# A change to a kernel

A Trainium2 kernel in Tile. Each change is traced through the code before it is run; then its result is given, and at the end why.

## The inputs

From the reference program:

~~~python
kernel_name = 'mk_xattn_ffn_d1_seqx_r4_a1f975'
~~~

The reference program's inputs, by name, type and shape:

~~~text
x: float32 [4, 512, 512]
ctx_1024: float32 [4, 512, 256]
L0_xattn_Wq: float32 [512, 512]
L0_xattn_bq: float32 [512]
L0_xattn_Wk: float32 [256, 512]
L0_xattn_bk: float32 [512]
L0_xattn_Wv: float32 [256, 512]
L0_xattn_bv: float32 [512]
L0_xattn_Wkv_dca: float32 [256, 1024]
L0_xattn_bkv_dca: float32 [1024]
L0_xattn_qn_w: float32 [32]
L0_xattn_qn_b: float32 [32]
L0_xattn_kn_w: float32 [32]
L0_xattn_kn_b: float32 [32]
L0_xattn_kn_dca_w: float32 [32]
L0_xattn_kn_dca_b: float32 [32]
L0_xattn_Wo: float32 [512, 512]
L0_xattn_bo: float32 [512]
L0_ffn_gate_w: float32 [64, 512]
L0_ffn_w_gate: float32 [64, 352, 512]
L0_ffn_w_up: float32 [64, 352, 512]
L0_ffn_w_down: float32 [64, 512, 352]
L0_ffn_sh_gate: float32 [704, 512]
L0_ffn_sh_up: float32 [704, 512]
L0_ffn_sh_down: float32 [512, 704]
~~~

## The kernel

This version passes the check below. Lines that stand in the diff are not repeated here, as marked.

~~~python
from contextlib import ExitStack
import concourse.bass as bass
import concourse.tile as tile
from concourse import mybir
from concourse.masks import make_identity, make_upper_triangular
from concourse._compat import with_exitstack
F32 = mybir.dt.float32
I32 = mybir.dt.int32
U32 = mybir.dt.uint32
AF = mybir.ActivationFunctionType
ALU = mybir.AluOpType
AX = mybir.AxisListType
P = 128
B, S, D = 4, 512, 512
SC, KD = 512, 256
DCA = 16
SM = SC - DCA
H, HD = 16, 32
NT = B * S // P
TB = S // P
NC = D // P
E, F, TOPK = 64, 352, 6
# ... lines 23 to 29 stand in the diff
SCALE = HD ** -0.5
LN_EPS, QK_EPS = 1e-5, 1e-6
WIDTHS = (160, 192, 224, 256, CAP)
BEFORE = 2
FAR = float(1 << 20)
@with_exitstack
def xattn_moe_kernel(ctx, tc, a, out):
    nc = tc.nc
    const = ctx.enter_context(tc.tile_pool(name="const", bufs=1))
    keep = ctx.enter_context(tc.tile_pool(name="keep", bufs=1))
    dram = ctx.enter_context(tc.tile_pool(name="dram", bufs=1, space=bass.MemoryType.DRAM))
    h2_d = dram.tile([B * S, D], F32, name="h2_d")
# ... lines 42 to 49 stand in the diff
    make_upper_triangular(nc, before, val=1.0, diag=False)
    ones = const.tile([P, P], F32, name="ones")
    nc.gpsimd.memset(ones, 1.0)
    mhalf = const.tile([P, H], F32, name="mhalf")
# ... lines 54 to 62 stand in the diff
    zero_i = const.tile([P, NCOL], I32, name="zero_i")
    nc.gpsimd.memset(zero_i, 0)
    nc.gpsimd.dma_start(list_d.rearrange("(p c) o -> p (c o)", p=P), zero_i)
    slot_get = keep.tile([P, NT, TOPK], I32, name="slot_get")
    top_w = keep.tile([P, NT, TOPK], F32, name="top_w")
    taken = keep.tile([P, E], F32, name="taken")
    nc.gpsimd.memset(taken, 0.0)
    def rstd_of(pool, var, n, eps, tag):
        ve = pool.tile([P, n], F32, tag=tag + "_ve", name=tag + "_ve")
        nc.vector.tensor_scalar(ve, var, eps, None, ALU.add)
        r = pool.tile([P, n], F32, tag=tag + "_r", name=tag + "_r")
        nc.gpsimd.tensor_tensor(r, ve, mhalf[:, :n], ALU.pow)
        return r
    def layernorm(pool, dst, src, tag):
        st = pool.tile([P, 6], F32, tag=tag + "_st", name=tag + "_st")
        nc.vector.bn_stats(st, src)
        mv = pool.tile([P, 2], F32, tag=tag + "_mv", name=tag + "_mv")
        nc.vector.bn_aggr(mv, st)
        r = rstd_of(pool, mv[:, 1:2], 1, LN_EPS, tag)
        nc.vector.tensor_scalar(dst, src, mv[:, 0:1], r, ALU.subtract, ALU.mult)
    with ExitStack() as att:
        wts = att.enter_context(tc.tile_pool(name="wts", bufs=1))
        kvp = att.enter_context(tc.tile_pool(name="kvp", bufs=2))
# ... lines 86 to 268 stand in the diff
            nc.vector.max_index(ti, top, ex)
            tf = small.tile([P, 8], F32, tag="r_tf", name="r_tf")
            nc.vector.tensor_copy(tf, ti)
            hot = w2.tile([P, TOPK, E], F32, tag="r_hot", name="r_hot")
            nc.vector.tensor_tensor(hot, expert_id.unsqueeze(1).to_broadcast([P, TOPK, E]),
# ... lines 274 to 301 stand in the diff
            has = small.tile([P, TOPK], F32, tag="r_has", name="r_has")
            nc.vector.tensor_scalar(has, slot, float(NSLOT), rw, ALU.is_lt, ALU.mult)
            nc.vector.tensor_tensor(top_w[:, t, :], top[:, :TOPK], has, ALU.mult)
            yield
            for k in range(TOPK):
                nc.gpsimd.indirect_dma_start(
                    out=list_d[:, :],
                    out_offset=bass.IndirectOffsetOnAxis(ap=put[:, k:k + 1], axis=0),
                    in_=token_id[:, t:t + 1], in_offset=None,
# ... lines 311 to 317 stand in the diff
            left = []
            for g in gens:
                try:
                    next(g)
                    left.append(g)
                except StopIteration:
                    pass
# ... lines 325 to 379 stand in the diff
    ewp = ctx.enter_context(tc.tile_pool(name="ewp", bufs=2))
    m2 = ctx.enter_context(tc.tile_pool(name="m2", bufs=2))
    cgp = ctx.enter_context(tc.tile_pool(name="cgp", bufs=6))
    psum = ctx.enter_context(tc.tile_pool(name="psum", bufs=1, space=bass.MemoryType.PSUM))
    banks = {n: [psum.tile([P, 512], F32, name=f"{n}{i}") for i in range(2)] for n in ("tx", "pg", "pu", "pd")}
    turn = dict.fromkeys(banks, 0)
    def bank(name):
        turn[name] ^= 1
        return banks[name][turn[name]]
    sgT = swp.tile([P, NC, FS], F32, name="sgT")
    suT = swp.tile([P, NC, FS], F32, name="suT")
    sdT = swp.tile([P, len(FSC), D], F32, name="sdT")
    nc.sync.dma_start(sgT, a["sh_gateT"].rearrange("(c p) n -> p c n", p=P))
    nc.sync.dma_start(suT, a["sh_upT"].rearrange("(c p) n -> p c n", p=P))
# ... lines 394 to 401 stand in the diff
        for dst, w in ((pg, wg), (pu, wu)):
            for c in range(NC):
                nc.tensor.matmul(dst[:fn, :n], w[:, c, f0:f0 + fn], xT[:, c, :],
                                 start=c == 0, stop=c == NC - 1)
        sg = m2.tile([P, 512], F32, tag="sg", name="sg")
        nc.scalar.activation(sg[:fn, :n], pg[:fn, :n], AF.Silu)
        nc.vector.tensor_tensor(hid[:fn, fc, :n], sg[:fn, :n], pu[:fn, :n], ALU.mult)
    def down(hid, chunks, wd, m):
        pd = bank("pd")
        for fc, (f0, fn) in enumerate(chunks):
            nc.tensor.matmul(pd, hid[:fn, fc, m * P:(m + 1) * P], wd[:fn, fc, :],
                             start=fc == 0, stop=fc == len(chunks) - 1)
        return pd
    def shared(b):
        hin = m2.tile([P, TB, D], F32, tag="hin", name="hin", bufs=1)
        nc.sync.dma_start(hin, h2_d[b * S:(b + 1) * S, :].rearrange("(m p) n -> p m n", p=P))
        yield
        xT = m2.tile([P, NC, S], F32, tag="sxT", name="sxT", bufs=1)
        for d in range(NC):
            tp = bank("tx")
            for m in range(TB):
                nc.tensor.transpose(tp[:, m * P:(m + 1) * P], hin[:, m, d * P:(d + 1) * P], ident)
            nc.vector.tensor_copy(xT[:, d, :], tp)
        hid = m2.tile([P, len(FSC), 512], F32, tag="hid", name="hid", bufs=1)
        for fc, (f0, fn) in enumerate(FSC):
            yield
            swiglu(hid, fc, f0, fn, sgT, suT, xT, S)
        for m in range(TB):
            yield
            pd = down(hid, FSC, sdT, m)
            t = b * TB + m
            nc.vector.tensor_tensor(acc[:, t, :], pd, acc[:, t, :], ALU.add)
    def weights(e):
        wg = ewp.tile([P, NC, F], F32, tag="wg", name="wg")
        nc.sync.dma_start(wg, a["w_gate"][e])
        wu = ewp.tile([P, NC, F], F32, tag="wu", name="wu")
        nc.sync.dma_start(wu, a["w_up"][e])
        wd = ewp.tile([P, len(FC), D], F32, tag="wd", name="wd")
        nf = F // P
# ... lines 441 to 455 stand in the diff
            x = m2.tile([P, D], F32, tag=f"xg{c}", name=f"xg{c}")
            nc.gpsimd.indirect_dma_start(
                out=x[:, :], out_offset=None, in_=h2_d[:, :],
                in_offset=bass.IndirectOffsetOnAxis(ap=lists[:, e * CT + c:e * CT + c + 1], axis=0))
            xg.append(x)
        return xg
    PE = mybir.EngineType.PE
    def where_full(c, kind, work):
        if c * P < WIDTHS[-2]:
            work()
        else:
            with tc.If(kind >= len(WIDTHS) - 1):
                work()
    def by_width(kind, work, lo=0, hi=len(WIDTHS)):
        if hi - lo == 1:
            work(WIDTHS[lo])
            return
        mid = (lo + hi) // 2
        with tc.If(kind < mid) as cmp:
            by_width(kind, work, lo, mid)
        with cmp.Else():
            by_width(kind, work, mid, hi)
    def turned_tokens(xg, kind):
        xT = m2.tile([P, NC, CAP], F32, tag="xT", name="xT")
        for c in range(CT):
            tp = bank("tx").rearrange("p (d n) -> p d n", d=NC)
            def turn():
                for d in range(NC):
                    nc.tensor.transpose(tp[:, d, :], xg[c][:, d * P:(d + 1) * P], ident)
            where_full(c, kind, turn)
            nc.vector.tensor_copy(xT[:, :, c * P:(c + 1) * P], tp)
        return xT
    def gate_up(hid, fc, f0, fn, wg, wu, xT, kind):
        pg = bank("pg")
        pu = bank("pu")
        def both(n):
            for dst, w in ((pg, wg), (pu, wu)):
                for c in range(NC):
                    nc.tensor.matmul(dst[:fn, :n], w[:, c, f0:f0 + fn], xT[:, c, :n],
                                     start=c == 0, stop=c == NC - 1)
        by_width(kind, both)
        sg = m2.tile([P, 512], F32, tag="sg", name="sg")
        nc.scalar.activation(sg[:fn, :CAP], pg[:fn, :CAP], AF.Silu)
        nc.vector.tensor_tensor(hid[:fn, fc, :CAP], sg[:fn, :CAP], pu[:fn, :CAP], ALU.mult)
    held = weights(0)
# ... lines 501 to 506 stand in the diff
    xg = {e: tokens(e) for e in range(2)}
    xT = turned_tokens(xg.pop(0), kinds[0])
    for e in range(E):
        (wg, wu, wd), xT_e = held, xT
        if e + 1 < E:
            held = weights(e + 1)
        if e + 2 < E:
            xg[e + 2] = tokens(e + 2)
        hid = m2.tile([P, len(FC), CAP], F32, tag="ehid", name="ehid")
        for fc, (f0, fn) in enumerate(FC):
            gate_up(hid, fc, f0, fn, wg, wu, xT_e, kinds[e])
        if e + 1 < E:
            xT = turned_tokens(xg.pop(e + 1), kinds[e + 1])
        eo = m2.tile([P, CT, D], F32, tag="eo", name="eo")
        for m in range(CT):
            pd = bank("pd")
            def project():
                for fc, (f0, fn) in enumerate(FC):
                    nc.tensor.matmul(pd, hid[:fn, fc, m * P:(m + 1) * P], wd[:fn, fc, :],
# ... lines 526 to 532 stand in the diff
                g = cgp.tile([P, D], F32, tag="g", name="g")
                nc.gpsimd.indirect_dma_start(
                    out=g[:, :], out_offset=None, in_=eo_d[:, :],
                    in_offset=bass.IndirectOffsetOnAxis(ap=slot_get[:, t, k:k + 1], axis=0))
                nc.vector.scalar_tensor_tensor(acc[:, t, :], g, top_w[:, t, k:k + 1], acc[:, t, :],
                                               ALU.mult, ALU.add)
                if k == TOPK - 1:
                    nc.sync.dma_start(out[t * P:(t + 1) * P, :], acc[:, t, :])
                yield
    early = combine(range(BEFORE * TB))
    for b in range(BEFORE, B):
        for n, _ in enumerate(shared(b)):
            for _ in range(4):
                next(early, None)
    for _ in early:
        pass
    for _ in combine(range(BEFORE * TB, NT)):
        pass
def kernel(**inputs):
    import numpy as np
    import concourse.bacc as bacc
# ... lines 554 to 579 stand in the diff
        v = np.ascontiguousarray(v)
        arrays[f"in_{n}"] = v
        aps[n] = nc.dram_tensor(f"in_{n}", v.shape, mybir.dt.from_np(v.dtype), kind="ExternalInput").ap()
    out = nc.dram_tensor("out", (B * S, D), F32, kind="ExternalOutput").ap()
    with tile.TileContext(nc) as tc:
        xattn_moe_kernel(tc, aps, out)
    r = run_bass_kernel_spmd(nc, [arrays], core_ids=[0])
    return r.results[0]["out"].reshape(B, S, D)
~~~

## The check

Each version is built for the chip and then run in the instruction-level simulator with its race detector on. The run must end, and the outputs must be finite and agree with the reference within bounds. A version can fail by a data race, a semaphore race, a deadlock, NaN or inf, wrong values, a read of memory that it has not written, or a refusal by the build. The simulator fills memory that was never written with NaN and refuses most reads of bytes that still belong to an earlier tile. Tile gives a tile its slot at its first write; tiles of one tag take their slots in the order in which the code first writes them, while other ready work may be reordered; a deadlock over slots is found when the kernel is built. The race detector takes semaphore waits and drains, with what follows from them, as order. Queue order serves between TensorE's matmuls and transposes, except in the row-tile case below; on another engine it does not order a compute instruction's write after an earlier compute instruction's read, whatever the distance. It also counts as data races, when nothing orders them, two engines on one PSUM bank and 32-partition quadrant, reads included; two matmuls from different row tiles of one tiling mode into one bank and quadrant; and two Pool instructions in which different Q7 cores both read or both write the same 16 partitions, the cores being counted from each operand's start partition. A wait on an engine's compute instruction covers its earlier compute instructions. Most reads of SBUF or PSUM bytes last written under another tensor's name are refused, padding included.

## Change 1, to the kernel above

~~~diff
--- before.py
+++ after.py
@@ -23,7 +23,7 @@
 CAP = 2 * ((B * S * TOPK + E - 1) // E)
 CT = CAP // P
 NCOL = E * CT
-NSLOT = P * NCOL
+NSLOT = E * CAP
 FS = 704
 FC = [(0, 128), (128, 128), (256, 96)]
 FSC = [(i * P, min(P, FS - i * P)) for i in range((FS + P - 1) // P)]
@@ -42,8 +42,7 @@
     list_d = dram.tile([NSLOT, 1], I32, name="list_d")
     eo_d = dram.tile([NSLOT, D], F32, name="eo_d")
     acc = keep.tile([P, NT, D], F32, name="acc")
-    for t in range(TB):
-        nc.sync.dma_start(acc[:, t, :], a["x"][t * P:(t + 1) * P, :])
+    nc.sync.dma_start(acc[:, 0, :], a["x"][0:P, :])
     ident = const.tile([P, P], F32, name="ident")
     make_identity(nc, ident)
     before = const.tile([P, P], F32, name="before")
@@ -54,9 +53,6 @@
     nc.gpsimd.memset(mhalf, -0.5)
     expert_id = const.tile([P, E], F32, name="expert_id")
     nc.gpsimd.iota(expert_id, pattern=[[1, E]], base=0, channel_multiplier=0,
-                   allow_small_or_imprecise_dtypes=True)
-    slot0 = const.tile([P, E], F32, name="slot0")
-    nc.gpsimd.iota(slot0, pattern=[[CT, E]], base=0, channel_multiplier=0,
                    allow_small_or_imprecise_dtypes=True)
     token_id = const.tile([P, NT], I32, name="token_id")
     nc.gpsimd.iota(token_id, pattern=[[P, NT]], base=0, channel_multiplier=1)
@@ -86,183 +82,217 @@
         w2 = att.enter_context(tc.tile_pool(name="w2", bufs=2))
         small = att.enter_context(tc.tile_pool(name="small", bufs=4))
         ps_s = att.enter_context(tc.tile_pool(name="ps_s", bufs=2, space=bass.MemoryType.PSUM))
-        ps_t = att.enter_context(tc.tile_pool(name="ps_t", bufs=2, space=bass.MemoryType.PSUM))
+        ps_x = att.enter_context(tc.tile_pool(name="ps_x", bufs=3, space=bass.MemoryType.PSUM))
         ps_c = att.enter_context(tc.tile_pool(name="ps_c", bufs=1, space=bass.MemoryType.PSUM))
-        ps_m = att.enter_context(tc.tile_pool(name="ps_m", bufs=1, space=bass.MemoryType.PSUM))
         wq = wts.tile([P, NC, D], F32, name="wq")
-        wkv = wts.tile([P, KD // P, 2 * D], F32, name="wkv")
-        wdca = wts.tile([P, KD // P, 2 * D], F32, name="wdca")
+        wk = wts.tile([P, KD // P, D], F32, name="wk")
+        wv = wts.tile([P, KD // P, D], F32, name="wv")
+        wkd = wts.tile([P, KD // P, D], F32, name="wkd")
+        wvd = wts.tile([P, KD // P, D], F32, name="wvd")
         wo = wts.tile([P, NC, D], F32, name="wo")
         gate = wts.tile([P, NC, E], F32, name="gate")
-        bq = wts.tile([P, D], F32, name="bq")
-        bo = wts.tile([P, D], F32, name="bo")
-        bkv = wts.tile([P, 2 * D], F32, name="bkv")
-        btail = wts.tile([P, 2 * D], F32, name="btail")
-        lnp = wts.tile([P, 6, HD], F32, name="lnp")
-        nc.sync.dma_start(wkv, a["wkv"].rearrange("(c p) n -> p c n", p=P))
-        nc.sync.dma_start(bkv, a["bkv"].partition_broadcast(P))
-        nc.scalar.dma_start(wdca, a["wdca"].rearrange("(c p) n -> p c n", p=P))
-        tail = SM % P
-        nc.scalar.dma_start(btail[:tail, :], a["bkv"].partition_broadcast(tail))
-        nc.scalar.dma_start(btail[tail:, :], a["bdca"].partition_broadcast(P - tail))
-        for i, n in enumerate(("qn_w", "qn_b", "kn_w", "kn_b")):
-            nc.scalar.dma_start(lnp[:, i, :], a[n].partition_broadcast(P))
-        for i, (n, m) in enumerate((("kn_w", "kn_dca_w"), ("kn_b", "kn_dca_b"))):
-            nc.scalar.dma_start(lnp[:tail, 4 + i, :], a[n].partition_broadcast(tail))
-            nc.scalar.dma_start(lnp[tail:, 4 + i, :], a[m].partition_broadcast(P - tail))
-        nc.sync.dma_start(wq, a["wq"].rearrange("(c p) n -> p c n", p=P))
-        nc.sync.dma_start(bq, a["bq"].partition_broadcast(P))
-        nc.sync.dma_start(wo, a["wo"].rearrange("(c p) n -> p c n", p=P))
-        nc.sync.dma_start(bo, a["bo"].partition_broadcast(P))
-        nc.sync.dma_start(gate, a["gate_wT"].rearrange("(c p) n -> p c n", p=P))
-        lnq = wts.tile([P, 2, HD], F32, name="lnq")
-        nc.vector.tensor_scalar(lnq, lnp[:, 0:2, :], SCALE, None, ALU.mult)
-        def transposed(dst, src, n):
-            tp = ps_t.tile([P, n, P], F32, tag="tp", name="tp")
+        rows = {n: wts.tile([P, 1, D], F32, name=n) for n in ("bq", "bk", "bv", "bkd", "bvd", "bo")}
+        lnp = wts.tile([P, 6], F32, name="lnp")
+        yd = wts.tile([B * DCA, KD], F32, name="yd")
+        ys = {}
+        def load_y(b):
+            for i in range(SC // P):
+                ys[b, i] = w2.tile([P, KD], F32, tag="y", name="y", bufs=5)
+                nc.sync.dma_start(ys[b, i], a["ctx"][b * SC + i * P:b * SC + (i + 1) * P, :])
+        def load_w(eng, dst, n):
+            eng.dma_start(dst, a[n].rearrange("(c p) n -> p c n", p=P))
+        def load_row(eng, n):
+            eng.dma_start(rows[n][:, 0, :], a[n].partition_broadcast(P))
+        load_w(nc.scalar, wk, "wk")
+        load_row(nc.scalar, "bk")
+        load_y(0)
+        load_w(nc.scalar, wq, "wq")
+        load_row(nc.scalar, "bq")
+        load_w(nc.sync, wv, "wv")
+        load_row(nc.sync, "bv")
+        nc.sync.dma_start(lnp, a["lnp"])
+        for b in range(B):
+            nc.sync.dma_start(yd[b * DCA:(b + 1) * DCA, :], a["ctx"][b * SC + SM:(b + 1) * SC, :])
+        load_w(nc.sync, wkd, "wkd")
+        load_row(nc.sync, "bkd")
+        load_w(nc.sync, wvd, "wvd")
+        load_row(nc.sync, "bvd")
+        load_row(nc.sync, "bo")
+        for t in range(1, TB):
+            nc.sync.dma_start(acc[:, t, :], a["x"][t * P:(t + 1) * P, :])
+        load_w(nc.sync, wo, "wo")
+        load_w(nc.sync, gate, "gate_wT")
+        def centred(w, n):
+            v = w.rearrange("p c (h d) -> p (c h) d", d=HD)
+            m = small.tile([P, NC * H], F32, tag="ce", name="ce")[:, :n * H]
+            nc.vector.tensor_reduce(m, v, AX.X, ALU.add)
+            nc.vector.tensor_scalar(m, m, -1.0 / HD, None, ALU.mult)
+            nc.vector.tensor_tensor(v, v, m.unsqueeze(2).to_broadcast([P, n * H, HD]), ALU.add)
+        for n, w in (("bk", wk), ("bq", wq)):
+            centred(w, w.shape[1])
+            centred(rows[n], 1)
+        nc.vector.tensor_scalar(lnp[:, 0:2], lnp[:, 0:2], SCALE, None, ALU.mult)
+        def bank():
+            return ps_x.tile([P, 512], F32, tag="x", name="x")
+        def transposes(src, n, m=P):
+            tp = bank().rearrange("p (c n) -> p c n", n=P)
             for c in range(n):
-                nc.tensor.transpose(tp[:, c, :], src[:, c * P:(c + 1) * P], ident)
-            nc.scalar.copy(dst, tp)
-        def head_norm(dst, src, w, b):
-            def heads(v):
-                return v.unsqueeze(2).to_broadcast([P, H, HD])
-            def lanes(v):
-                return v.unsqueeze(1).to_broadcast([P, H, HD])
-            mean = small.tile([P, H], F32, tag="hn_mean", name="hn_mean")
-            nc.vector.tensor_reduce(mean, src, AX.X, ALU.add)
-            nc.vector.tensor_scalar(mean, mean, 1.0 / HD, None, ALU.mult)
-            cen = w2.tile([P, H, HD], F32, tag="hn_cen", name="hn_cen")
-            nc.vector.tensor_tensor(cen, src, heads(mean), ALU.subtract)
-            sq = w2.tile([P, H, HD], F32, tag="hn_sq", name="hn_sq")
-            nc.gpsimd.tensor_tensor(sq, cen, cen, ALU.mult)
+                nc.tensor.transpose(tp[:, c, :m], src[:, c * P:(c + 1) * P], ident[:m, :m])
+            return tp[:, :n, :m]
+        def head_norm(dst, ps, bias, j, m=P):
+            cen = w2.tile([P, D], F32, tag="hn_cen", name="hn_cen")
+            nc.vector.tensor_tensor(cen[:m], ps[:m], bias[:m, 0, :], ALU.add)
+            sq = w2.tile([P, D], F32, tag="hn_sq", name="hn_sq")
+            nc.gpsimd.tensor_tensor(sq[:m], cen[:m], cen[:m], ALU.mult)
             yield
             var = small.tile([P, H], F32, tag="hn_var", name="hn_var")
-            nc.vector.tensor_reduce(var, sq, AX.X, ALU.add)
-            nc.vector.tensor_scalar(var, var, 1.0 / HD, None, ALU.mult)
-            r = rstd_of(small, var, H, QK_EPS, "hn")
-            yield
-            nc.vector.tensor_tensor(sq, cen, heads(r), ALU.mult)
-            nc.gpsimd.tensor_tensor(cen, sq, lanes(w), ALU.mult)
-            nc.gpsimd.tensor_tensor(dst, cen, lanes(b), ALU.add)
-            yield
+            nc.vector.tensor_reduce(var[:m], sq[:m].rearrange("p (h d) -> p h d", h=H), AX.X, ALU.add)
+            nc.vector.tensor_scalar(var[:m], var[:m], 1.0 / HD, QK_EPS, ALU.mult, ALU.add)
+            r = small.tile([P, H], F32, tag="hn_r", name="hn_r")
+            nc.gpsimd.tensor_tensor(r[:m], var[:m], mhalf[:m], ALU.pow)
+            yield
+            nc.gpsimd.tensor_tensor(sq[:m].rearrange("p (h d) -> p h d", h=H),
+                                    cen[:m].rearrange("p (h d) -> p h d", h=H),
+                                    r[:m].unsqueeze(2).to_broadcast([m, H, HD]), ALU.mult)
+            yield
+            tp = transposes(sq[:m], NC, m)
+            nc.scalar.activation(dst, tp, AF.Identity, bias=lnp[:, j + 1:j + 2], scale=lnp[:, j:j + 1])
+        def project(ps, lT, w, m=P):
+            n = w.shape[1]
+            for c in range(n):
+                nc.tensor.matmul(ps[:m], lT[:, c, :], w[:, c, :], start=c == 0, stop=c == n - 1)
+        vd = wts.tile([B * DCA, D], F32, name="vd")
+        kTd = wts.tile([P, B, NC, NC * DCA], F32, name="kTd")
+        nc.gpsimd.memset(kTd, 0.0)
+        def tails():
+            m = B * DCA
+            centred(wkd, KD // P)
+            centred(rows["bkd"], 1)
+            ydT = w2.tile([P, KD // P, m], F32, tag="ydT", name="ydT", bufs=1)
+            nc.scalar.copy(ydT, transposes(yd, KD // P, m))
+            yield
+            pv = bank()
+            project(pv, ydT, wvd, m)
+            nc.vector.tensor_tensor(vd, pv[:m], rows["bvd"][:m, 0, :], ALU.add)
+            nc.gpsimd.dma_start(kvs[0][1][SM % P:, NC - 1, :], vd[:DCA, :])
+            yield
+            pk = bank()
+            project(pk, ydT, wkd, m)
+            kd = w2.tile([P, NC, m], F32, tag="kd", name="kd", bufs=1)
+            yield from head_norm(kd, pk, rows["bkd"], 4, m)
+            yield
+            for r in range(NC):
+                nc.gpsimd.tensor_copy(kTd[r * HD:(r + 1) * HD, :, :, r * DCA:(r + 1) * DCA],
+                                      kd[r * HD:(r + 1) * HD].rearrange("p g (b k) -> p b g k", b=B))
         def context_tile(b, i, kT, kv):
-            y = w2.tile([P, KD], F32, tag="y", name="y")
-            nc.sync.dma_start(y, a["ctx"][b * SC + i * P:b * SC + (i + 1) * P, :])
-            yield
-            last = i == SC // P - 1
+            y = ys.pop((b, i))
             yT = w2.tile([P, KD // P, P], F32, tag="yT", name="yT")
-            transposed(yT, y, KD // P)
-            parts = [(yT, wkv)]
-            if last:
-                yD = w2.tile([P, KD // P, P], F32, tag="yD", name="yD", bufs=1)
-                nc.gpsimd.memset(yD, 0.0)
-                nc.gpsimd.tensor_copy(yD[:, :, tail:], yT[:, :, tail:])
-                yM = w2.tile([P, KD // P, P], F32, tag="yM", name="yM", bufs=1)
-                nc.gpsimd.memset(yM, 0.0)
-                nc.gpsimd.tensor_copy(yM[:, :, :tail], yT[:, :, :tail])
-                parts = [(yM, wkv), (yD, wdca)]
-            yield
-            for n in range(2):
-                pk = ps_m.tile([P, D], F32, tag="mm", name="pk")
-                steps = [(l[:, c, :], r[:, c, n * D:(n + 1) * D]) for l, r in parts for c in range(KD // P)]
-                for s, (l, r) in enumerate(steps):
-                    nc.tensor.matmul(pk, l, r, start=s == 0, stop=s == len(steps) - 1)
-                nc.vector.tensor_tensor(kv[:, i, n * D:(n + 1) * D], pk,
-                                        (btail if last else bkv)[:, n * D:(n + 1) * D], ALU.add)
-                yield
-            kn = w2.tile([P, D], F32, tag="kn", name="kn")
-            k = kv[:, i, :].rearrange("p (h t d) -> p h t d", h=H, t=2)[:, :, 0, :]
-            j = 4 if last else 2
-            yield from head_norm(kn.rearrange("p (h d) -> p h d", h=H), k, lnp[:, j, :], lnp[:, j + 1, :])
-            transposed(kT[:, :, i * P:(i + 1) * P], kn, NC)
+            nc.scalar.copy(yT, transposes(y, KD // P))
+            yield
+            pk = bank()
+            project(pk, yT, wk)
+            steps = head_norm(kT[:, :, i * P:(i + 1) * P], pk, rows["bk"], 2)
+            next(steps)
+            yield
+            pv = bank()
+            project(pv, yT, wv)
+            m = min(P, SM - i * P)
+            nc.vector.tensor_tensor(kv[:m, i, :], pv[:m], rows["bv"][:m, 0, :], ALU.add)
+            if m < P and b:
+                nc.gpsimd.dma_start(kv[m:, i, :], vd[b * DCA:(b + 1) * DCA, :])
+            yield
+            yield from steps
         def query_tile(t, qT):
             xn = w2.tile([P, D], F32, tag="xn", name="xn")
             layernorm(small, xn, acc[:, t, :], "ln1")
-            nc.gpsimd.tensor_tensor(acc[:, t, :], acc[:, t, :], bo, ALU.add)
             yield
             xnT = w2.tile([P, NC, P], F32, tag="T", name="xnT", bufs=3)
-            transposed(xnT, xn, NC)
-            yield
-            pq = ps_m.tile([P, D], F32, tag="mm", name="pq")
-            for c in range(NC):
-                nc.tensor.matmul(pq, xnT[:, c, :], wq[:, c, :], start=c == 0, stop=c == NC - 1)
-            q = w2.tile([P, D], F32, tag="q", name="q")
-            nc.vector.tensor_tensor(q, pq, bq, ALU.add)
-            qn = w2.tile([P, D], F32, tag="qn", name="qn")
-            yield from head_norm(qn.rearrange("p (h d) -> p h d", h=H), q.rearrange("p (h d) -> p h d", h=H),
-                                 lnq[:, 0, :], lnq[:, 1, :])
-            transposed(qT, qn, NC)
-        def scores(qT, kT, j):
-            ps = ps_s.tile([P, 2, SC], F32, tag="ps", name="ps")
-            for i in range(2):
-                c, r = divmod(2 * j + i, H // NC)
-                r0 = r * HD
-                nc.tensor.matmul(ps[:, i, :], qT[r0:r0 + HD, c, :], kT[r0:r0 + HD, c, :],
+            nc.scalar.copy(xnT, transposes(xn, NC))
+            nc.gpsimd.tensor_tensor(acc[:, t, :], acc[:, t, :], rows["bo"][:, 0, :], ALU.add)
+            yield
+            pq = bank()
+            project(pq, xnT, wq)
+            yield from head_norm(qT, pq, rows["bq"], 0)
+        def tail_softmax(t, qT, tails_of):
+            b = t // TB
+            ps = bank()
+            for g in range(NC):
+                nc.tensor.matmul(ps[:, g * NC * DCA:(g + 1) * NC * DCA], qT[:, g, :], kTd[:, b, g, :],
                                  start=True, stop=True)
-            nm = small.tile([P, 2], F32, tag="nm", name="nm")
-            nc.vector.tensor_reduce(nm, ps[:, :, :SM], AX.X, ALU.max, negate=True)
-            nd = small.tile([P, 2], F32, tag="nd", name="nd")
-            nc.vector.tensor_reduce(nd, ps[:, :, SM:], AX.X, ALU.max, negate=True)
-            pr = w2.tile([P, 2, SC], F32, tag="pr", name="pr", bufs=3)
-            sums = small.tile([P, 2, 2], F32, tag="sums", name="sums")
-            for i in range(2):
-                nc.scalar.activation(pr[:, i, :SM], ps[:, i, :SM], AF.Exp, bias=nm[:, i:i + 1],
-                                     accum_out=sums[:, 0, i:i + 1])
-            sh = small.tile([P, 2, DCA], F32, tag="sh", name="sh")
-            nc.vector.tensor_tensor(sh, ps[:, :, SM:], nd.unsqueeze(2).to_broadcast([P, 2, DCA]), ALU.add)
-            nc.scalar.activation(pr[:, :, SM:], sh, AF.Exp)
-            return pr, sums
-        def normalize(pr, sums):
-            nc.vector.tensor_reduce(sums[:, 1, :], pr[:, :, SM:], AX.X, ALU.add)
-            rs = small.tile([P, 2, 2], F32, tag="rs", name="rs")
-            nc.vector.reciprocal(rs, sums)
-            for i in range(2):
-                nc.vector.tensor_scalar(pr[:, i, :SM], pr[:, i, :SM], rs[:, 0, i:i + 1], None, ALU.mult)
-            nc.vector.tensor_tensor(pr[:, :, SM:], pr[:, :, SM:],
-                                    rs[:, 1, :].unsqueeze(2).to_broadcast([P, 2, DCA]), ALU.mult)
-        def turned(pr):
-            pT = []
-            for i in range(2):
-                tp = ps_t.tile([P, SC // P, P], F32, tag="tp", name="tp")
-                for c in range(SC // P):
-                    nc.tensor.transpose(tp[:, c, :], pr[:, i, c * P:(c + 1) * P], ident)
-                pT.append(w2.tile([P, SC // P, P], F32, tag="pT", name="pT", bufs=3))
-                if i:
-                    nc.scalar.copy(pT[i], tp)
-                else:
-                    nc.vector.tensor_copy(pT[i], tp)
+            s = ps[:, :H * DCA].rearrange("p (h k) -> p h k", h=H)
+            nd = small.tile([P, H], F32, tag="nd", name="nd")
+            nc.vector.tensor_reduce(nd, s, AX.X, ALU.max)
+            pd = w2.tile([P, H, DCA], F32, tag="pd", name="pd")
+            nc.vector.tensor_tensor(pd, s, nd.unsqueeze(2).to_broadcast([P, H, DCA]), ALU.subtract)
+            nc.scalar.activation(pd, pd, AF.Exp)
+            rd = small.tile([P, H], F32, tag="rd", name="rd")
+            nc.vector.tensor_reduce(rd, pd, AX.X, ALU.add)
+            nc.vector.reciprocal(rd, rd)
+            tails_of[t] = (pd, rd, small.tile([P, H], F32, tag="sm", name="sm"))
+        def scores(t, g, qT, kT, sm):
+            pr = w2.tile([P, NC, SC], F32, tag="pr", name="pr")
+            pss = []
+            for r in range(NC):
+                if r % 2 == 0:
+                    pss.append(ps_s.tile([P, 2, SC], F32, tag="ps", name="ps"))
+                nc.tensor.matmul(pss[-1][:, r % 2, :SM], qT[r * HD:(r + 1) * HD, g, :],
+                                 kT[r * HD:(r + 1) * HD, g, :SM], start=True, stop=True)
+            nm = small.tile([P, NC], F32, tag="nm", name="nm")
+            for r in range(0, NC, 2):
+                nc.vector.tensor_reduce(nm[:, r:r + 2], pss[r // 2][:, :, :SM], AX.X, ALU.max, negate=True)
+            for r in range(NC):
+                nc.scalar.activation(pr[:, r, :SM], pss[r // 2][:, r % 2, :SM], AF.Exp, bias=nm[:, r:r + 1],
+                                     accum_out=sm[:, g * NC + r:g * NC + r + 1])
+            return pr
+        def mix_tail(pr, g, pd, rd, sm):
+            hs = slice(g * NC, (g + 1) * NC)
+            f = small.tile([P, NC], F32, tag="f", name="f")
+            nc.vector.tensor_tensor(f, sm[:, hs], rd[:, hs], ALU.mult)
+            nc.vector.tensor_tensor(pr[:, :, SM:], pd[:, hs, :], f.unsqueeze(2).to_broadcast([P, NC, DCA]),
+                                    ALU.mult)
+        def turned(pr, c):
+            tp = bank().rearrange("p (h n) -> p h n", n=P)
+            for r in range(NC):
+                nc.tensor.transpose(tp[:, r, :], pr[:, r, c * P:(c + 1) * P], ident)
+            pT = w2.tile([P, NC, P], F32, tag="pT", name="pT", bufs=5)
+            if c == NC - 1:
+                nc.vector.tensor_copy(pT, tp)
+            else:
+                nc.scalar.copy(pT, tp)
             return pT
-        def values(pc, pT, kv, j):
-            for i in range(2):
-                h = 2 * j + i
-                c0, r = divmod(h, H // NC)
-                v0 = h * 2 * HD + HD
-                for c in range(SC // P):
-                    nc.tensor.matmul(pc[r * HD:(r + 1) * HD, c0, :], kv[:, c, v0:v0 + HD], pT[i][:, c, :],
-                                     start=c == 0, stop=c == SC // P - 1)
+        def values(pc, g, c, pT, kv):
+            for r in range(NC):
+                h = g * NC + r
+                nc.tensor.matmul(pc[r * HD:(r + 1) * HD, g, :], kv[:, c, h * HD:(h + 1) * HD], pT[:, r, :],
+                                 start=c == 0, stop=c == SC // P - 1)
+        def context_of(pc, sm, cT):
+            rs = small.tile([P, H], F32, tag="rs", name="rs")
+            nc.vector.reciprocal(rs, sm)
+            wide = w2.tile([P, H, HD], F32, tag="wide", name="wide")
+            nc.gpsimd.tensor_copy(wide, rs.unsqueeze(2).to_broadcast([P, H, HD]))
+            pb = transposes(wide.rearrange("p h d -> p (h d)"), NC)
+            rb = w2.tile([P, NC, P], F32, tag="rb", name="rb")
+            nc.scalar.copy(rb, pb)
+            nc.vector.tensor_tensor(cT, pc, rb, ALU.mult)
         def finish(t, cT):
-            po = ps_m.tile([P, D], F32, tag="mm", name="po")
-            for c in range(NC):
-                nc.tensor.matmul(po, cT[:, c, :], wo[:, c, :], start=c == 0, stop=c == NC - 1)
+            po = bank()
+            project(po, cT, wo)
             nc.vector.tensor_tensor(acc[:, t, :], po, acc[:, t, :], ALU.add)
             h2 = w2.tile([P, D], F32, tag="h2", name="h2")
             layernorm(small, h2, acc[:, t, :], "ln2")
             nc.sync.dma_start(h2_d[t * P:(t + 1) * P, :], h2)
             yield
             hT = w2.tile([P, NC, P], F32, tag="T", name="hT", bufs=3)
-            transposed(hT, h2, NC)
-            yield
-            pl = ps_m.tile([P, D], F32, tag="mm", name="pl")
-            for c in range(NC):
-                nc.tensor.matmul(pl[:, :E], hT[:, c, :], gate[:, c, :], start=c == 0, stop=c == NC - 1)
+            nc.scalar.copy(hT, transposes(h2, NC))
+            yield
+            pl = bank()
+            project(pl[:, :E], hT, gate)
             nm = small.tile([P, 1], F32, tag="r_nm", name="r_nm")
             nc.vector.tensor_reduce(nm, pl[:, :E], AX.X, ALU.max, negate=True)
             ex = small.tile([P, E], F32, tag="r_ex", name="r_ex")
             se = small.tile([P, 1], F32, tag="r_se", name="r_se")
             nc.scalar.activation(ex, pl[:, :E], AF.Exp, bias=nm, accum_out=se)
             yield
-            re = small.tile([P, 1], F32, tag="r_re", name="r_re")
-            nc.vector.reciprocal(re, se)
-            nc.vector.tensor_scalar(ex, ex, re, None, ALU.mult)
             top = small.tile([P, 8], F32, tag="r_top", name="r_top")
             nc.vector.max(top, ex)
             ti = small.tile([P, 8], U32, tag="r_ti", name="r_ti")
@@ -274,28 +304,27 @@
                                     tf[:, :TOPK].unsqueeze(2).to_broadcast([P, TOPK, E]), ALU.is_equal)
             goes = small.tile([P, E], F32, tag="r_goes", name="r_goes")
             nc.vector.tensor_reduce(goes, hot.rearrange("p k e -> p e k"), AX.X, ALU.add)
-            pp = ps_m.tile([P, D], F32, tag="mm", name="pp")
+            pp = bank()
             nc.tensor.matmul(pp[:, :E], before, goes, start=True, stop=False)
             nc.tensor.matmul(pp[:, :E], ones, taken, start=False, stop=True)
-            place = small.tile([P, E], F32, tag="r_place", name="r_place")
-            nc.scalar.copy(place, pp[:, :E])
+            re = small.tile([P, 1], F32, tag="r_re", name="r_re")
+            nc.vector.reciprocal(re, se)
+            nc.vector.tensor_scalar(top[:, :TOPK], top[:, :TOPK], re, None, ALU.mult)
             ws = small.tile([P, 1], F32, tag="r_ws", name="r_ws")
             nc.vector.tensor_reduce(ws, top[:, :TOPK], AX.X, ALU.add)
             nc.vector.tensor_scalar(ws, ws, 1e-20, None, ALU.add)
             rw = small.tile([P, 1], F32, tag="r_rw", name="r_rw")
             nc.vector.reciprocal(rw, ws)
             yield
-            nc.vector.tensor_tensor(taken, taken, goes, ALU.add)
-            sl = small.tile([P, E], F32, tag="r_sl", name="r_sl")
-            nc.vector.scalar_tensor_tensor(sl, place, float(NCOL), slot0, ALU.mult, ALU.add)
-            for c in range(1, CT + 1):
-                st = small.tile([P, E], F32, tag="r_st", name="r_st")
-                nc.vector.tensor_scalar(st, place, float(c * P), FAR if c == CT else float(1 - P * NCOL),
-                                        ALU.is_ge, ALU.mult)
-                nc.vector.tensor_tensor(sl, sl, st, ALU.add)
-            nc.vector.tensor_tensor(hot, hot, sl.unsqueeze(1).to_broadcast([P, TOPK, E]), ALU.mult)
+            nc.vector.tensor_tensor(hot, hot, pp[:, :E].unsqueeze(1).to_broadcast([P, TOPK, E]), ALU.mult)
+            nc.gpsimd.tensor_tensor(taken, taken, goes, ALU.add)
+            place = small.tile([P, TOPK], F32, tag="r_place", name="r_place")
+            nc.vector.tensor_reduce(place, hot, AX.X, ALU.add)
             slot = small.tile([P, TOPK], F32, tag="r_slot", name="r_slot")
-            nc.vector.tensor_reduce(slot, hot, AX.X, ALU.add)
+            nc.vector.scalar_tensor_tensor(slot, tf[:, :TOPK], float(CAP), place, ALU.mult, ALU.add)
+            far = small.tile([P, TOPK], F32, tag="r_far", name="r_far")
+            nc.vector.tensor_scalar(far, place, float(CAP), FAR, ALU.is_ge, ALU.mult)
+            nc.vector.tensor_tensor(slot, slot, far, ALU.add)
             put = small.tile([P, TOPK], I32, tag="r_put", name="r_put")
             nc.vector.tensor_copy(put, slot)
             nc.vector.tensor_scalar(slot_get[:, t, :], slot, float(NSLOT - 1), None, ALU.min)
@@ -311,7 +340,7 @@
                     bounds_check=NSLOT - 1, oob_is_err=False)
         def new_context():
             return (kvp.tile([P, NC, SC], F32, tag="kT", name="kT"),
-                    kvp.tile([P, SC // P, 2 * D], F32, tag="kv", name="kv"))
+                    kvp.tile([P, SC // P, D], F32, tag="kv", name="kv"))
         def new_query():
             return w2.tile([P, NC, P], F32, tag="qT", name="qT")
         def run(gens):
@@ -325,55 +354,60 @@
             return left
         kvs = {0: new_context()}
         qTs = {0: new_query()}
-        first = [context_tile(0, i, *kvs[0]) for i in range(SC // P)] + [query_tile(0, qTs[0])]
-        for i in range(0, len(first), 2):
-            side = first[i:i + 2]
-            while side:
-                side = run(side)
-        NJ = H // 2
-        units = [(t, j) for t in range(NT) for j in range(NJ)]
+        tail = {}
+        side = [context_tile(0, i, *kvs[0]) for i in range(SC // P)] + [query_tile(0, qTs[0])]
+        while side:
+            side = run(side)
+        for _ in tails():
+            pass
+        tail_softmax(0, qTs[0], tail)
+        units = [(t, g) for t in range(NT) for g in range(NC)]
         made = {}
-        AHEAD = 2
         def make(u):
-            t, j = units[u]
-            made[u] = scores(qTs[t], kvs[t // TB][0], j)
-        for u in range(AHEAD):
-            make(u)
-        normalize(*made[0])
-        ask, side = [], []
-        for u, (t, j) in enumerate(units):
+            t, g = units[u]
+            made[u] = scores(t, g, qTs[t], kvs[t // TB][0], tail[t][2])
+        make(0)
+        ask, side = [query_tile(1, qTs.setdefault(1, new_query()))], []
+        for u, (t, g) in enumerate(units):
             b, i = divmod(t, TB)
-            if j == 0:
+            if g == 0:
                 pc = ps_c.tile([P, NC, P], F32, tag="pc", name="pc")
                 if b + 1 < B:
                     if i == 0:
                         kvs[b + 1] = new_context()
                         for tn in range((b + 1) * TB, (b + 2) * TB):
                             nc.sync.dma_start(acc[:, tn, :], a["x"][tn * P:(tn + 1) * P, :])
+                        load_y(b + 1)
                     side.append(context_tile(b + 1, i, *kvs[b + 1]))
-                if t + 1 < NT:
-                    qTs[t + 1] = new_query()
-                    ask = [query_tile(t + 1, qTs[t + 1])]
-            pT = turned(made.pop(u)[0])
-            if j == NJ - AHEAD:
-                while ask:
-                    ask = run(ask)
+            if g == NC - 1:
                 if i == TB - 1:
                     while side:
                         side = run(side)
-            if u + AHEAD < len(units):
-                make(u + AHEAD)
+                while ask:
+                    ask = run(ask)
+                if t + 1 < NT:
+                    tail_softmax(t + 1, qTs[t + 1], tail)
+                if t + 2 < NT:
+                    qTs[t + 2] = new_query()
+                    ask = [query_tile(t + 2, qTs[t + 2])]
             if u + 1 < len(units):
-                normalize(*made[u + 1])
-            values(pc, pT, kvs[b][1], j)
+                make(u + 1)
+            pr = made.pop(u)
+            mix_tail(pr, g, *tail[t])
+            pT = []
+            for c in range(SC // P):
+                pT.append(turned(pr, c))
+                if c == 1:
+                    side = run(side)
+            ask = run(ask)
+            for c in range(SC // P):
+                values(pc, g, c, pT[c], kvs[b][1])
             ask = run(ask)
             side = run(side)
-            if j == NJ - 1:
+            if g == NC - 1:
                 cT = w2.tile([P, NC, P], F32, tag="T", name="cT", bufs=3)
-                nc.vector.tensor_copy(cT, pc)
-                while side:
-                    side = run(side)
-                side = [finish(t, cT)]
+                context_of(pc, tail[t][2], cT)
+                side.append(finish(t, cT))
         while side:
             side = run(side)
     swp = ctx.enter_context(tc.tile_pool(name="swp", bufs=1))
@@ -394,8 +428,6 @@
     nfull = FS // P
     nc.sync.dma_start(sdT[:, :nfull, :], a["sh_downT"][:nfull * P, :].rearrange("(c p) n -> p c n", p=P))
     nc.sync.dma_start(sdT[:FS - nfull * P, nfull, :], a["sh_downT"][nfull * P:, :])
-    lists = swp.tile([P, NCOL], I32, name="lists")
-    nc.gpsimd.dma_start(lists, list_d.rearrange("(p c) o -> p (c o)", p=P))
     def swiglu(hid, fc, f0, fn, wg, wu, xT, n):
         pg = bank("pg")
         pu = bank("pu")
@@ -441,15 +473,27 @@
         nc.sync.dma_start(wd[:, :nf, :], a["w_down"][e, :nf * P, :].rearrange("(c p) n -> p c n", p=P))
         nc.sync.dma_start(wd[:F - nf * P, nf, :], a["w_down"][e, nf * P:, :])
         return wg, wu, wd
-    total = bank("tx")
-    nc.tensor.matmul(total[:, :E], ones, taken, start=True, stop=True)
-    over = swp.tile([P, len(WIDTHS) - 1, E], F32, name="over")
-    for i, w in enumerate(WIDTHS[:-1]):
-        nc.vector.tensor_scalar(over[:, i, :], total[:, :E], float(w), None, ALU.is_gt)
-    kind_f = swp.tile([P, E], F32, name="kind_f")
-    nc.vector.tensor_reduce(kind_f, over.rearrange("p w e -> p e w"), AX.X, ALU.add)
+    lists = swp.tile([P, NCOL], I32, name="lists")
     kind_i = swp.tile([P, E], I32, name="kind_i")
-    nc.vector.tensor_copy(kind_i, kind_f)
+    def plan():
+        by_row = list_d.rearrange("(r p) o -> r (p o)", p=P)
+        tl = bank("tx")
+        for r0 in range(0, NCOL, P):
+            rn = min(P, NCOL - r0)
+            li = m2.tile([P, P], I32, tag="li", name="li")
+            nc.gpsimd.dma_start(li[:rn, :], by_row[r0:r0 + rn, :])
+            lf = m2.tile([P, P], F32, tag="lf", name="lf")
+            nc.vector.tensor_copy(lf[:rn, :], li[:rn, :])
+            nc.tensor.transpose(tl[:, r0:r0 + rn], lf[:rn, :], ident[:rn, :rn])
+        nc.vector.tensor_copy(lists, tl[:, :NCOL])
+        total = bank("tx")
+        nc.tensor.matmul(total[:, :E], ones, taken, start=True, stop=True)
+        over = swp.tile([P, len(WIDTHS) - 1, E], F32, name="over")
+        for i, w in enumerate(WIDTHS[:-1]):
+            nc.vector.tensor_scalar(over[:, i, :], total[:, :E], float(w), None, ALU.is_gt)
+        kind_f = swp.tile([P, E], F32, name="kind_f")
+        nc.vector.tensor_reduce(kind_f, over.rearrange("p w e -> p e w"), AX.X, ALU.add)
+        nc.vector.tensor_copy(kind_i, kind_f)
     def tokens(e):
         xg = []
         for c in range(CT):
@@ -501,6 +545,8 @@
     for b in range(BEFORE):
         for _ in shared(b):
             pass
+        if b == 0:
+            plan()
     kinds = [nc.values_load(kind_i[0:1, e:e + 1], engines=[PE], min_val=0, max_val=len(WIDTHS) - 1,
                             skip_runtime_bounds_check_because="a sum of len(WIDTHS) - 1 comparisons")
              for e in range(E)]
@@ -526,7 +572,7 @@
                                      start=fc == 0, stop=fc == len(FC) - 1)
             where_full(m, kinds[e], project)
             nc.scalar.copy(eo[:, m, :], pd)
-        nc.sync.dma_start(eo_d.rearrange("(p c) n -> p c n", p=P)[:, e * CT:(e + 1) * CT, :], eo)
+        nc.sync.dma_start(eo_d[e * CAP:(e + 1) * CAP, :].rearrange("(c p) n -> p c n", p=P), eo)
     def combine(tiles):
         for t in tiles:
             for k in range(TOPK):
@@ -554,26 +600,27 @@
     from concourse.bass_utils import run_bass_kernel_spmd
     i = {n: np.asarray(v) for n, v in inputs.items()}
     x_, f_ = "L0_xattn_", "L0_ffn_"
-    def head_major(w):
-        s = w.shape[:-1]
-        return np.swapaxes(w.reshape(s + (2, H, HD)), -3, -2).reshape(s + (2 * D,))
+    def k_v(w):
+        w = w.reshape(w.shape[:-1] + (H, 2, HD))
+        return [w[..., j, :].reshape(w.shape[:-3] + (D,)) for j in range(2)]
     def experts(w):
         return w.reshape(E, F, NC, P).transpose(0, 3, 2, 1)
     host = {
         "x": i["x"].reshape(B * S, D),
         "ctx": i["ctx_1024"].reshape(B * SC, KD),
         "wq": i[x_ + "Wq"], "bq": i[x_ + "bq"],
-        "wkv": np.concatenate([i[x_ + "Wk"], i[x_ + "Wv"]], axis=1),
-        "bkv": np.concatenate([i[x_ + "bk"], i[x_ + "bv"]]),
-        "wdca": head_major(i[x_ + "Wkv_dca"]), "bdca": head_major(i[x_ + "bkv_dca"]),
         "wo": i[x_ + "Wo"], "bo": i[x_ + "bo"],
         "gate_wT": i[f_ + "gate_w"].T,
         "w_gate": experts(i[f_ + "w_gate"]), "w_up": experts(i[f_ + "w_up"]),
         "w_down": i[f_ + "w_down"].transpose(0, 2, 1),
         "sh_gateT": i[f_ + "sh_gate"].T, "sh_upT": i[f_ + "sh_up"].T, "sh_downT": i[f_ + "sh_down"].T,
     }
-    for n in ("qn_w", "qn_b", "kn_w", "kn_b", "kn_dca_w", "kn_dca_b"):
-        host[n] = i[x_ + n]
+    host["wk"], host["wv"] = k_v(np.concatenate([i[x_ + "Wk"], i[x_ + "Wv"]], axis=1))
+    host["bk"], host["bv"] = k_v(np.concatenate([i[x_ + "bk"], i[x_ + "bv"]]))
+    host["wkd"], host["wvd"] = np.split(i[x_ + "Wkv_dca"], 2, axis=1)
+    host["bkd"], host["bvd"] = np.split(i[x_ + "bkv_dca"], 2)
+    host["lnp"] = np.stack([np.tile(i[x_ + n], P // HD) for n in
+                            ("qn_w", "qn_b", "kn_w", "kn_b", "kn_dca_w", "kn_dca_b")], axis=1)
     nc = bacc.Bacc("TRN2", target_bir_lowering=False, num_devices=1)
     arrays, aps = {}, {}
     for n, v in host.items():
~~~

### Trace

1. Hunks in order, no judgement.
 - NSLOT becomes E*CAP. The acc loads are split and slot0 is removed.
 - Pools: ps_t and ps_m go, and ps_x (bufs=3, tag "x") comes in beside ps_s (2) and ps_c (1).
 - Weights are split into wk/wv/wkd/wvd. Bias rows, lnp[P,6], yd and load_y (tag "y", bufs=5) are new.
 - centred() edits weights and biases in place. transposes() draws on bank(), and project() writes to the tile that its caller passes.
 - head_norm works on hn_cen/hn_sq. tails() makes vd, kd and kTd.
 - context_tile and query_tile are rewritten. tail_softmax, scores by group, mix_tail, turned by chunk, values and context_of are new.
 - finish: slots are e*CAP+place, and pp is read straight from PSUM.
 - Driver: all five starting generators run in one round-robin, where before they ran in pairs. Main units are (t, g).
 - plan() loads the lists by row and transposes them. eo_d is written slot-major. Host arrays follow.

2. Constants. CAP = 2*((12288+63)//64) = 384, CT = 3, NCOL = 192. E*CAP = 24576 = 128*192, so NSLOT keeps its value. Slot e*384+c*128+p matches both `"(r p) o -> r (p o)"` with r = e*3+c and the eo_d write `"(c p) n -> p c n"`. The new layout agrees on all sides.

3. PSUM space. A ps_s tile [P,2,512] is 2 banks, times 2 bufs = 4. ps_x takes 3 and ps_c takes 1. Total 8 of 8, which fits.

4. SBUF in the attention phase, bytes: const 2688, keep 33792, wts 53280, kvp 32768, w2 75264, small about 7680. The sum is about 205472 against about 212992 usable. The margin exceeds 5 KiB.

5. Do the new algebra and host layouts hold? k_v takes [...,0,:] and [...,1,:] of (H,2,HD), the old `"p (h t d)"` reading. Wkv_dca was [k|v] before head_major, so np.split gives the same halves. Centring W and b per head equals subtracting the mean. The tail weight is pd*sm*rd, later divided by sm, leaving pd*rd. kTd is block diagonal and column g*64+r*16+k is head 4g+r. Values agree.

6. PSUM groups. The Trainium skill's PSUM page says first_mm clears a bank's written bits on the quadrants written. In values, the four r groups sit in four quadrants, and group g ends before g+1 starts. scores puts the four row tiles into four different banks. No bits are lost and no row tiles meet.

7. Do the kTd copies with start partitions 32, 64 and 96 clash with other Pool work? They use cores 0-1 on partitions of cores 2-7. The memset of kTd is ordered by the chain Pool product, PE transpose, ACT activation, Pool copy. Most later Pool work hangs on banks written after tail_softmax, which reads kTd. A LayerNorm pow of a later tile has no such chain, and whether the two can clash in that window is not settled here. It stays open as a minor risk.

8. Slots at start-up. The driver is
 `side = [context_tile(0, i, *kvs[0]) for i in range(SC // P)] + [query_tile(0, qTs[0])]`, then `while side: side = run(side)`.
 run takes one step of each generator, so the code order is:
 - Round 1: contexts 0,1,2,3 each do `nc.scalar.copy(yT, transposes(y, KD // P))`, then the query's LayerNorm.
 - Round 2: pk0, pk1, pk2, pk3, each with hn_cen and hn_sq, then xnT.
 - Round 3: pv0, pv1, pv2, pv3, then pq.
 The replaced driver used `side = first[i:i + 2]`, at most two contexts at once.

9. Tag "yT": `yT = w2.tile([P, KD // P, P], F32, tag="yT", name="yT")` has no bufs argument and w2 has bufs=2. yT0 and yT1 take both slots. yT2 needs a slot, and a slot is free only when every accessor of its tile is done. yT0's readers are `project(pk, yT, wk)` in round 2 and `project(pv, yT, wv)` in round 3. So yT2's write must follow pv0's matmuls.

10. Could pv0 simply run ahead? pv0 is a bank() tile, tag "x". First writes of that tag go in code order: tp(y0), tp(y1), tp(y2), tp(y3), pk0, pk1, pk2, pk3, xnT, pv0. With three banks:
 - tp(y0) and tp(y1) are written, copied to yT0 and yT1, and freed.
 - tp(y2) is written and held, since its ACT copy has no yT slot. tp(y3) is written and held likewise.
 - pk0 takes the third bank, cen0 reads it, it is freed. pk1 does the same with cen1.
 - pk2 is next. Its matmul reads yT2, which does not exist yet.
 pv0 may not be first written before pk2. The ring is: pk2 waits on yT2, yT2 on yT0's release, the release on pv0, and pv0 on its turn after pk2.

11. Does something else break the ring? The y tag has five slots, so all four y tiles are loaded; that is no help. No other generator reads yT0. Only pv0 releases yT0 and only pv1 releases yT1, both after pk2 in tag "x". Reordering ready work does not help, since neither pk2 nor pv0 is ever ready.

12. The same question for hn_cen and hn_sq (2 bufs, five users). cen0 is freed by a Pool product that needs no bank. sq0 is freed by a transpose whose bank comes after pq, and pq needs only a bank and xnT. That chain moves on by itself, so the only ring is the yT one.

13. Steady state. Only one context_tile is in side at a time, so yT needs at most two slots. finish takes 6 steps and a tile gives 8 side runs, so finishes do not overlap. pT has 5 bufs for 4 uses; pr, pd and qT need two each. No further ring there.

14. plan(): `tl` and `total` come from the tx banks after shared(0) has written both. list_d is read after the scatters as a tracked DRAM tile. Nothing unwritten is read.

15. Weighing. The yT ring lies in the first rounds, does not depend on timing, and is met when the kernel is built. The Pool clash of step 7 is open and would come later. The forecast is a slot deadlock found at build.

Verdict before the run: it deadlocks (chance of passing: 7 in 100).

### Result

The version deadlocked.

~~~text
DeadlockException: Deadlock detected!
Tile yT_191 (needed by I-195, InstTensorCopy from kernel.py::190) is waiting for a slot of tag 'yT' (without tag= or offset=, a tile's tag is its name) of pool 'w2' (bufs=2); all of that tag's slots are held by yT_181, yT_186.
Tile xn_728 (needed by I-737, InstTensorScalarPtr from kernel.py::78) is waiting for a slot of tag 'xn' (without tag= or offset=, a tile's tag is its name) of pool 'w2' (bufs=2); all of that tag's slots are held by xn_201, xn_468.
Tile ln1_mv_2458 (needed by I-2459, InstBNStatsAggregate from kernel.py::76) is waiting for a slot of tag 'ln1_mv' (without tag= or offset=, a tile's tag is its name) of pool 'small' (bufs=4); all of that tag's slots are held by ln1_mv_1159, ln1_mv_1587, ln1_mv_2016, ln1_mv_731.
Tile y_2069 (needed by I-2070, InstDMACopy from kernel.py::101) is waiting for a slot of tag 'y' (without tag= or offset=, a tile's tag is its name) of pool 'w2' (bufs=5); all of that tag's slots are held by y_2067, y_410, y_412, y_414, y_416.
Tile ln1_st_4183 (needed by I-4184, InstBNStats from kernel.py::74) is waiting for a slot of tag 'ln1_st' (without tag= or offset=, a tile's tag is its name) of pool 'small' (bufs=4); all of that tag's slots are held by ln1_st_2456, ln1_st_2884, ln1_st_3312, ln1_st_3741.
If the tiles on a line above must be live at the same time, raise bufs= for their tag or give some of them another tag.
  line 631, in kernel: with tile.TileContext(nc) as tc:
~~~

## Trying a fix

Steps 8 to 11 found this fault. `yT_191` is context 2's `yT`, and `yT_181` and `yT_186` are those of contexts 0 and 1, which only `pv0` and `pv1` release. `yT3` waits in the same way, so all four starting contexts need a slot.

~~~diff
--- before.py
+++ after.py
@@ -187,5 +187,5 @@
         def context_tile(b, i, kT, kv):
             y = ys.pop((b, i))
-            yT = w2.tile([P, KD // P, P], F32, tag="yT", name="yT")
+            yT = w2.tile([P, KD // P, P], F32, tag="yT", name="yT", bufs=4)
             nc.scalar.copy(yT, transposes(y, KD // P))
             yield
~~~

Four slots let `pk2` and `pk3` run before `pv0`; three would leave `yT3` waiting. Two more slots cost 2048 bytes, about 207520 of about 212800 in all. While `pq` waits for an `hn_cen` slot it holds one bank, and the transpose of `sq0` takes another, so that chain moves. The main risk left is the open Pool clash around the `kTd` copies, which the deadlock would have hidden. Chance of passing: 70 in 100.

The patched version passed the check.

The run confirms that four `yT` slots clear the slot deadlock and that no second fault shows in the check; the patched version was not run on a chip. The patch cures the fault and keeps the round-robin over all five starting generators. It gives up 2048 bytes per partition. Stepping at most two contexts at a time where `side` is built would also do, at the cost of that overlap. No Pool clash was reported in this run.

## Why change 1 failed

The deciding rule is Tile's: tiles of one tag are first written in code order, so a last reader that needs a bank cannot overtake an earlier bank tile that waits for the full tag. The counts come from the code. Before the change, `side = first[i:i + 2]` stepped at most two contexts at once, and two slots were enough. The other lines of the message are likely work backed up behind the first.

On a chip. The build stops while the instructions are being ordered, so no program exists and nothing reaches a chip.

The trace in hindsight. The forecast was right, and by the real cause. Steps 8 to 11 decided it: round order, two yT slots, then the code order of tag `x`. The recount gives CAP 384, NSLOT 24576, 8 PSUM banks, 6 calls per finish and 8 side runs per tile.

Step 12's side chain closes no ring: pq's matmuls need no hn slot, and while pq holds one bank the transposes can use another. Step 7's open Pool clash could not show in the version that deadlocked. The patched version has the same kTd lines and passed, so the detector reported none in that schedule. No step rested on left-out lines.

To carry over. When a change steps more generators round-robin, count the tiles of each tag that are live before any last reader is reached. Then check whether that last reader needs a slot of another tag whose earlier first write waits on the tag that is full.
